# Reordering the start-up work (column shuffle, folding of the first norm into Q, K and V, zeroing of the stacked buffers) around the first two pipeline trips

A Trainium2 kernel in raw Bass, reviewed for correctness before it was run.

## The reference

~~~python
import numpy as np
import jax
import jax.numpy as jnp
def _softmax(x, axis=-1):
    return jax.nn.softmax(x, axis=axis)
def _gelu(x):
    return jax.nn.gelu(x, approximate=True)
def _silu(x):
    return jax.nn.silu(x)
def _sigmoid(x):
    return jax.nn.sigmoid(x)
def _layernorm(x, axis=-1, eps=1e-05):
    m = jnp.mean(x, axis=axis, keepdims=True)
    v = jnp.var(x, axis=axis, keepdims=True)
    return (x - m) / jnp.sqrt(v + eps)
def _scatter_add(tgt, idx, src, axis=0):
    return tgt.at[idx].add(src)
def _segment_sum(src, seg, n):
    return jax.ops.segment_sum(src, seg, n)
kernel_name = 'mk_xattn_seq_d1_seqx_r4_f74cc1'
def setup_inputs(seed: int=0):
    np.random.seed(seed)
    _w = jnp.asarray
    def _rec_inputs():
        import jax
        import jax.numpy as jnp
        _rk = jax.random.key(seed)
        x = 7.22e-05 + 1 * jax.random.normal(jax.random.fold_in(_rk, 1), (128, 128, 256), jnp.float32)
        _lenS = 128 - jax.random.randint(jax.random.fold_in(_rk, 7), (128,), 0, max(1, 128 // 4) + 1, jnp.int32)
        _lenS2 = 128 - jax.random.randint(jax.random.fold_in(_rk, 8), (128,), 0, max(1, 128 // 4) + 1, jnp.int32)
        _ctx_1024P = jax.random.normal(jax.random.fold_in(_rk, 11), (128, 16, 256), jnp.float32)
        _ctx_1024c = jax.random.dirichlet(jax.random.fold_in(_rk, 511), 0.3 * jnp.ones((16,), jnp.float32), (128, 128))
        _ctx_1024t = jnp.einsum('bsk,bkd->bsd', _ctx_1024c, _ctx_1024P)
        _ctx_1024t = _ctx_1024t * jax.lax.rsqrt(jnp.mean(jnp.square(_ctx_1024t)) + 1e-12) * 0.953939
        ctx_1024 = 4.13588e-05 + 0.999923 * (_ctx_1024t + 0.3 * jax.random.normal(jax.random.fold_in(_rk, 611), (128, 128, 256), jnp.float32))
        _validS = jnp.arange(128)[None, :] < _lenS[:, None]
        _validS2 = jnp.arange(128)[None, :] < _lenS2[:, None]
        _causal = jnp.tril(jnp.ones((128, 128), dtype=bool))
        mask_BxSxS2_fk0 = jnp.where(jnp.broadcast_to(_validS2[:, None, :], (128, 128, 128)), 0.0, 1.0).astype(jnp.float32)
        return (x, ctx_1024, mask_BxSxS2_fk0)
    x, ctx_1024, mask_BxSxS2_fk0 = _rec_inputs()
    def _L0_xattn_setup():
        import jax, jax.numpy as jnp
        import numpy as np
        import math
        B, S, D, H, FF = (4, 512, 256, 16, 1024)
        HD = D // H
        EPS = 1e-05
        def _layer_norm(x, g, b):
            m = jnp.mean(x, axis=-1, keepdims=True)
            v = jnp.mean((x - m) ** 2, axis=-1, keepdims=True)
            return (x - m) * jax.lax.rsqrt(v + EPS) * g + b
        def _self_attn(x, mask, Wq, bq, Wk, bk, Wv, bv, Wo, bo):
            b, s, d = x.shape
            q = (x @ Wq.T + bq).reshape(b, s, H, HD)
            k = (x @ Wk.T + bk).reshape(b, s, H, HD)
            v = (x @ Wv.T + bv).reshape(b, s, H, HD)
            score = jnp.einsum('bshd,bthd->bhst', q, k) / math.sqrt(HD)
            score = score + (1.0 - mask[:, None, :, :]) * -1000000000.0
            p = jax.nn.softmax(score, axis=-1)
            o = jnp.einsum('bhst,bthd->bshd', p, v).reshape(b, s, d)
            return o @ Wo.T + bo
        key = jax.random.key(seed)
        ks = jax.random.split(key, 16)
        sd = 0.02
        inp = {'tgt': jax.random.normal(ks[0], (B, S, D), jnp.float32), 'memory': jax.random.normal(ks[1], (B, S, D), jnp.float32), 'mask': jnp.broadcast_to(jnp.tril(jnp.ones((S, S), jnp.float32)), (B, S, S)), 'Wq': jax.random.normal(ks[2], (D, D), jnp.float32) * sd, 'bq': jnp.zeros((D,), jnp.float32), 'Wk': jax.random.normal(ks[3], (D, D), jnp.float32) * sd, 'bk': jnp.zeros((D,), jnp.float32), 'Wv': jax.random.normal(ks[4], (D, D), jnp.float32) * sd, 'bv': jnp.zeros((D,), jnp.float32), 'Wo': jax.random.normal(ks[5], (D, D), jnp.float32) * sd, 'bo': jnp.zeros((D,), jnp.float32), 'Wg': jax.random.normal(ks[6], (D, D), jnp.float32) * sd, 'bg': jnp.zeros((D,), jnp.float32), 'W1': jax.random.normal(ks[7], (FF, D), jnp.float32) * sd, 'b1': jnp.zeros((FF,), jnp.float32), 'W2': jax.random.normal(ks[8], (D, FF), jnp.float32) * sd, 'b2': jnp.zeros((D,), jnp.float32), 'g1': jnp.ones((D,), jnp.float32), 'be1': jnp.zeros((D,), jnp.float32), 'g2': jnp.ones((D,), jnp.float32), 'be2': jnp.zeros((D,), jnp.float32)}
        return inp
    _L0_xattn_all = _L0_xattn_setup()
    _L0_xattn_in = {k: v for k, v in _L0_xattn_all.items() if k in ('Wq', 'bq', 'Wk', 'bk', 'Wv', 'bv', 'Wo', 'bo', 'Wg', 'bg', 'W1', 'b1', 'W2', 'b2', 'g1', 'be1', 'g2', 'be2')}
    del _L0_xattn_all
    return {'x': x, 'ctx_1024': ctx_1024, 'mask_BxSxS2_fk0': mask_BxSxS2_fk0, 'L0_xattn_Wq': _L0_xattn_in['Wq'], 'L0_xattn_bq': _L0_xattn_in['bq'], 'L0_xattn_Wk': _L0_xattn_in['Wk'], 'L0_xattn_bk': _L0_xattn_in['bk'], 'L0_xattn_Wv': _L0_xattn_in['Wv'], 'L0_xattn_bv': _L0_xattn_in['bv'], 'L0_xattn_Wo': _L0_xattn_in['Wo'], 'L0_xattn_bo': _L0_xattn_in['bo'], 'L0_xattn_Wg': _L0_xattn_in['Wg'], 'L0_xattn_bg': _L0_xattn_in['bg'], 'L0_xattn_W1': _L0_xattn_in['W1'], 'L0_xattn_b1': _L0_xattn_in['b1'], 'L0_xattn_W2': _L0_xattn_in['W2'], 'L0_xattn_b2': _L0_xattn_in['b2'], 'L0_xattn_g1': _L0_xattn_in['g1'], 'L0_xattn_be1': _L0_xattn_in['be1'], 'L0_xattn_g2': _L0_xattn_in['g2'], 'L0_xattn_be2': _L0_xattn_in['be2']}
def reference(x, ctx_1024, mask_BxSxS2_fk0, L0_xattn_Wq, L0_xattn_bq, L0_xattn_Wk, L0_xattn_bk, L0_xattn_Wv, L0_xattn_bv, L0_xattn_Wo, L0_xattn_bo, L0_xattn_Wg, L0_xattn_bg, L0_xattn_W1, L0_xattn_b1, L0_xattn_W2, L0_xattn_b2, L0_xattn_g1, L0_xattn_be1, L0_xattn_g2, L0_xattn_be2):
    import jax
    import jax.numpy as jnp
    def _L0_xattn_ref(tgt, memory, mask, Wq, bq, Wk, bk, Wv, bv, Wo, bo, Wg, bg, W1, b1, W2, b2, g1, be1, g2, be2):
        import jax, jax.numpy as jnp
        import numpy as np
        import math
        B, S, D, H, FF = (4, 512, 256, 16, 1024)
        HD = D // H
        EPS = 1e-05
        def _layer_norm(x, g, b):
            m = jnp.mean(x, axis=-1, keepdims=True)
            v = jnp.mean((x - m) ** 2, axis=-1, keepdims=True)
            return (x - m) * jax.lax.rsqrt(v + EPS) * g + b
        def _self_attn(x, mask, Wq, bq, Wk, bk, Wv, bv, Wo, bo):
            b, s, d = x.shape
            q = (x @ Wq.T + bq).reshape(b, s, H, HD)
            k = (x @ Wk.T + bk).reshape(b, s, H, HD)
            v = (x @ Wv.T + bv).reshape(b, s, H, HD)
            score = jnp.einsum('bshd,bthd->bhst', q, k) / math.sqrt(HD)
            score = score + (1.0 - mask[:, None, :, :]) * -1000000000.0
            p = jax.nn.softmax(score, axis=-1)
            o = jnp.einsum('bhst,bthd->bshd', p, v).reshape(b, s, d)
            return o @ Wo.T + bo
        tgt1 = _layer_norm(tgt, g1, be1)
        tgt = tgt + _self_attn(tgt1, mask, Wq, bq, Wk, bk, Wv, bv, Wo, bo)
        tgt = tgt + (memory @ Wg.T + bg)
        tgt1 = _layer_norm(tgt, g2, be2)
        ff = jax.nn.relu(tgt1 @ W1.T + b1) @ W2.T + b2
        return tgt + ff
    x = _L0_xattn_ref(x, ctx_1024, mask_BxSxS2_fk0, L0_xattn_Wq, L0_xattn_bq, L0_xattn_Wk, L0_xattn_bk, L0_xattn_Wv, L0_xattn_bv, L0_xattn_Wo, L0_xattn_bo, L0_xattn_Wg, L0_xattn_bg, L0_xattn_W1, L0_xattn_b1, L0_xattn_W2, L0_xattn_b2, L0_xattn_g1, L0_xattn_be1, L0_xattn_g2, L0_xattn_be2)
    return x
_drawn_inputs = setup_inputs
def setup_inputs(seed=0):
    import zlib
    import numpy as np
    out = dict(_drawn_inputs(seed))
    spreads = {'L0_xattn_bq': (0.0, 0.8),
     'L0_xattn_bk': (0.0, 0.8),
     'L0_xattn_bv': (0.0, 0.1),
     'L0_xattn_bo': (0.0, 0.1),
     'L0_xattn_bg': (0.0, 0.1),
     'L0_xattn_b1': (0.0, 0.1),
     'L0_xattn_b2': (0.0, 0.1),
     'L0_xattn_g1': (1.0, 0.6),
     'L0_xattn_be1': (0.0, 0.8),
     'L0_xattn_g2': (1.0, 0.6),
     'L0_xattn_be2': (0.0, 0.591)}
    factors = {'L0_xattn_Wq': 8.0, 'L0_xattn_Wk': 8.0}
    for name, (base, spread) in spreads.items():
        noise = np.random.default_rng([zlib.crc32(name.encode()), seed]).standard_normal(out[name].shape)
        drawn = base * np.exp(spread * noise) if base else spread * noise
        out[name] = jnp.asarray(drawn.astype(out[name].dtype))
    for name, factor in factors.items():
        out[name] = (out[name] * factor).astype(out[name].dtype)
    return out
~~~

## The kernel before

This version passed the check below.

Parts that the change does not touch are left out, as marked.

~~~python
from contextlib import ExitStack
import concourse.bass as bass
from concourse import mybir
ALU = mybir.AluOpType
ACT = mybir.ActivationFunctionType
F32 = mybir.dt.float32
F32R = mybir.dt.float32r
P = 128
EPS = 1e-5
MASKED = 1e9
HIGHEST = 3.0e38
TICKS = 13
SCORE_TICKS = {2: 3, 3: 4, 5: 5, 6: 6, 7: 7}
UP_TICKS = (0, 2, 4, 7)
HIDDEN_TICKS = (1, 3, 5, 8)
RELU_TICKS = (0, 3, 5, 7)
DOWN_TICKS = (9, 10, 11, 12)
EXP_TICKS = (0, 1, 2, 3, 5, 6, 7, 9)
INVERT_TICKS = (5, 9)
TURN_TICKS = (3, 4, 5, 7, 9, 10, 12)
VECTORS = (("g1", 2), ("be1", 2), ("g2", 2), ("be2", 2), ("bq", 2), ("bk", 2), ("b1", 8), ("even_odd", 2))
def later(g):
    return not (isinstance(g, int) and g == 0)
def is_at(i, n):
    return isinstance(i, int) and i == n
def head_of(c, h):
    return 8 * (h // 2) + 2 * c + h % 2
def xattn_block(nc, x, memory, mask, wqT, wkT, wvT, woT, wgT, w1T, w2T,
                vectors, rows, identity, out):
    B, S, D = x.shape
    FF = w1T.shape[1]
    H = 16
    HD = D // H
    GB = 2
    GROUPS = B // GB
    ROWS = GB * S
    KT = D // P
    FT = FF // P
    CH = 4
    CPB = H // CH
    CHUNKS = GB * CPB
    HJ = FT // 2
    HALF = CPB * HD
# ... lines 44 to 48 left out
    with ExitStack() as ctx:
        def sb(name, shape, dt=F32):
            return ctx.enter_context(nc.sbuf_tensor(name, shape, dt))
        def bank(name):
            return ctx.enter_context(nc.psum_tensor(name, [P, 512], F32))
        def sem(name):
            return ctx.enter_context(nc.semaphore(name))
# ... lines 56 to 74 left out
        w1, w2 = tiles("1", KT), tiles("2", FT)
        x_in = sb("x_in", [P, GB, D])
        stats1, mv1 = sb("stats1", [P, GB, 6]), sb("mv1", [P, GB, 2])
        var1, var2 = sb("var1", [P, GB]), sb("var2", [P, GB])
        xhat = sb("xhat", [P, GB, D])
        xT = [sb("xT_hi", [P, KT, ROWS], F32R), sb("xT_lo", [P, KT, ROWS], F32R)]
        q = [sb("q_hi", [P, KT, ROWS], F32R), sb("q_lo", [P, KT, ROWS], F32R)]
# ... lines 82 to 99 left out
        stats2, mv2 = sb("stats2", [P, GB, 6]), sb("mv2", [P, GB, 2])
        rstd1, rstd2 = sb("rstd1", [P, GB]), sb("rstd2", [P, GB])
        one = sb("one", [P, H])
        eps, minus_half = sb("eps", [P, GB]), sb("minus_half", [P, GB])
# ... lines 104 to 122 left out
        rows_summed, constants_set = sem("rows_summed"), sem("constants_set")
        shift_ready, shift_added = sem("shift_ready"), sem("shift_added")
        pads_set, be1w_set = sem("pads_set"), sem("be1w_set")
        x_loaded, mem_loaded, mask_loaded = sem("x_loaded"), sem("mem_loaded"), sem("mask_loaded")
        xres_loaded, y_stored = sem("xres_loaded"), sem("y_stored")
        ln1_stats, ln1_mean, ln1_var, ln1_rstd, ln1_ready = (
            sem(f"ln1_{n}") for n in ("stats", "mean", "var", "rstd", "ready"))
        x_turned, x_hi, x_split = sem("x_turned"), sem("x_hi"), sem("x_split")
        q_ready, q_high, q_split = sem("q_ready"), sem("q_high"), sem("q_split")
        k_ready, k_high, k_split = sem("k_ready"), sem("k_high"), sem("k_split")
        zeros_set = sem("zeros_set")
        q_stacked, k_stacked = sem("q_stacked"), sem("k_stacked")
        v_ready, values_set, bias_ready = sem("v_ready"), sem("values_set"), sem("bias_ready")
# ... lines 136 to 149 left out
        def stages_before(i):
            if isinstance(i, int):
                return min(max(i + 1, 0), GROUPS), min(max(i - 1, 0), GROUPS)
            return i + 1, i - 1
        def run(eng, iteration, ahead=2, after_first=None, after_second=None):
            def peeled(i):
                iteration(i, *(0 <= g < GROUPS for g in (i + 2, i + 1, i, i - 1, i - 2)))
            for i in range(-2, GROUPS + 2):
                peeled(i)
                if i == -2 and after_first is not None:
                    after_first()
                if i == -1 and after_second is not None:
                    after_second()
        SETUP = {"q": (wqT, KT), "k": (wkT, KT), "v": (wvT, KT), "o": (woT, KT), "g": (wgT, KT),
                 "1": (w1T, KT), "2": (w2T, FT)}
        SPLIT_AT = {n: j + 1 for j, n in enumerate(SETUP)}
        SHIFTED = "qkv1"
        SHIFTS_AT = {"q": ffn_ps[:, 0:KT], "k": score_ps[0][:, 0:KT], "v": score_ps[1][:, 0:D],
                     "1": value_ps[:, 0:FT]}
        TERMS = 3
        by_chunk = {name: hid[:, n].rearrange("p j r -> p (j r)") for n, name in enumerate("qk")}
        def raw(name):
            if name in by_chunk:
# ... lines 173 to 183 left out
        def _(sp):
            def load_weight(name):
                src, k = SETUP[name]
                sp.dma_start(loaded(name).rearrange("p (k n) -> p k n", k=k),
                             src.rearrange("(k p) n -> p k n", p=P)).then_inc(weight_loaded[name], 16)
            sp.dma_start(x_in[:], x_rows[0]).then_inc(x_loaded, 16)
            sp.dma_start(vec[:], vectors).then_inc(vec_loaded, 16)
            first = VECTORS[0][1] + VECTORS[1][1] + VECTORS[2][1] + VECTORS[3][1]
            sp.dma_start(qk_bias[:], vectors[:, first:first + 2 * KT].rearrange("(r x) n -> x r n", r=CPB)
                         ).then_inc(bias_loaded, 16)
            load_weight("q")
            sp.dma_start(ident[:], identity).then_inc(ident_loaded, 16)
            load_weight("k")
            load_weight("v")
            sp.dma_start(row[:].rearrange("p n d -> p (n d)"),
                         rows.rearrange("(a d) -> a d", a=1).broadcast_to([P, 4 * D])
                         ).then_inc(row_loaded, 16)
            sp.dma_start(mask_in[:], mask_rows[0]).then_inc(mask_loaded, 16)
            load_weight("o")
            load_weight("g")
            sp.dma_start(mem_in[:], mem_cols[0]).then_inc(mem_loaded, 16)
            sp.dma_start(x_res[:], x_rows[0]).then_inc(xres_loaded, 16)
            load_weight("1")
            load_weight("2")
            def known(i, low, high):
                return not isinstance(i, int) or low <= i < high
            def iteration(i, norm, front, attn_, out_, ffn):
                if front:
                    g = i + 1
                    if g < 2:
                        sp.wait_ge(zeros_set, 4)
                    else:
                        sp.wait_ge(scores_ready, CHUNKS * (g - 1))
                    sp.wait_ge(q_split, g + 1)
                    for j, high_low in enumerate((1, 0, 0)):
                        sp.dma_start(q_stack[g % 2][32 * j:32 * j + 32].bitcast(F32),
                                     q[high_low][:].bitcast(F32)).then_inc(q_stacked, 16)
                    sp.wait_ge(k_split, g + 1)
                    for e in range(2):
                        for j, high_low in enumerate((0, 1, 0)):
                            to = 32 * j + HD * e
                            sp.dma_start(k_stack[g % 2][to:to + HD, :, e].bitcast(F32),
                                         kk[high_low][HALF * e:HALF * (e + 1)].bitcast(F32)
                                         ).then_inc(k_stacked, 16)
                    if known(i, 1, GROUPS):
                        sp.wait_ge(mem_split, i)
                        sp.dma_start(mem_in[:], mem_cols[i]).then_inc(mem_loaded, 16)
                if is_at(i, GROUPS - 1):
                    sp.wait_ge(mem_split, i)
                    sp.dma_start(mem_in[:], mem_cols[i]).then_inc(mem_loaded, 16)
                if known(i, 1, GROUPS):
                    sp.wait_ge(resid_ready, i)
                    sp.dma_start(x_res[:], x_rows[i]).then_inc(xres_loaded, 16)
                if known(i, -1, GROUPS - 2):
                    sp.wait_ge(bias_ready, i + 2)
                    sp.dma_start(mask_in[:], mask_rows[i + 2]).then_inc(mask_loaded, 16)
                if known(i, -2, GROUPS - 3):
                    sp.wait_ge(ln1_ready, i + 3)
                    sp.dma_start(x_in[:], x_rows[i + 3]).then_inc(x_loaded, 16)
                if ffn:
                    sp.wait_ge(y_summed, i - 1)
                    sp.dma_start(out_rows[i - 2], y[:]).then_inc(y_stored, 16)
            run(sp, iteration, ahead=3)
            sp.wait_ge(y_stored, 16 * GROUPS)
        @block.scalar
        def _(act):
# ... lines 250 to 273 left out
            def copy_inverses(g):
# ... lines 275 to 277 left out
                act.activation(inv[:].rearrange("p k r -> p (k r)"), turn_ps[0][:, :], ACT.Copy
                               ).then_inc(inv_copied, 1)
            def iteration(i, norm, front, attn_, out_, ffn):
                for t in range(TICKS):
                    if out_ and t == 0:
# ... lines 283 to 285 left out
                    if front and t == 0:
                        g = i + 1
                        split_high(by_tile[1], xT[0], x_turned, g + 1, v_ready,
                                   g if later(g) else None, x_hi)
                    if attn_ and t == EXP_TICKS[0]:
                        exponentials(i, 0)
                    if is_at(i, 2) and t == 0:
                        act.wait_ge(shift_added, 4)
                    if attn_ and t == 7:
                        copy_turned(i, TURN_TICKS.index(t))
# ... lines 296 to 310 left out
                    if front and t == 2:
                        g = i + 1
                        if not later(g):
                            act.wait_ge(shift_added, 2)
                        act.wait_ge(q_ready, g + 1)
                        if later(g):
# ... lines 317 to 332 left out
            def high_parts():
                for n, name in enumerate("og12"):
# ... lines 335 to 342 left out
                    act.activation(weights[name][0][:], raw(name), ACT.Copy).then_inc(weights_hi, 1)
            run(act, iteration, after_second=high_parts)
        @block.vector
        def _(dve):
            dve.memset(v_pad[:], 0.0).then_inc(pads_set, 1)
            dve.wait_ge(vec_loaded, 16)
            dve.wait_ge(pads_set, 1)
            def set_columns(name):
                dve.wait_ge(weight_loaded[name], 16)
                dve.tensor_copy(raw(name).rearrange("p (t x r) -> p t x r", t=2 * KT, r=CPB),
                                loaded(name).rearrange("p (t r x) -> p t x r", t=2 * KT, r=CPB)
                                ).then_inc(columns_set, 1)
            def add_shift(name):
# ... lines 356 to 361 left out
                add = dve.tensor_tensor(dst, SHIFTS_AT[name], dst, ALU.add)
                if name != "q":
                    add.then_inc(shift_added, 1)
                    return
                add.then_inc(folded, 1)
                dve.wait_ge(folded, 1)
                dve.tensor_scalar(bqc, bqc, -HD ** -0.5, None, ALU.mult).then_inc(shift_added, 1)
            def low_part(name):
                dve.tensor_tensor(weights[name][1][:], raw(name), weights[name][0][:], ALU.subtract
                                  ).then_inc(split_lo, 1)
            def fold_and_split(name):
                if name in by_chunk:
                    dve.wait_ge(columns_set, SHIFTED.index(name) + 1)
                dve.wait_ge(weight_loaded[name], 16)
                add_shift(name)
                view = raw(name).rearrange("p (k n) -> p k n", k=KT)
                for j in range(KT):
                    last = dve.tensor_scalar(view[:, j, :], view[:, j, :], g1c[:, j:j + 1],
                                             -HD ** -0.5 if name == "q" else 1.0, ALU.mult, ALU.mult)
                last.then_inc(folded, 1)
                n = SHIFTED.index(name)
                dve.wait_ge(folded, n + 2)
                dve.tensor_copy(weights[name][0][:], raw(name)).then_inc(split_hi, 1)
                dve.wait_ge(split_hi, n + 1)
                low_part(name)
            def keys_and_values():
                fold_and_split("k")
                fold_and_split("v")
            def low_parts():
                dve.tensor_tensor(bow, bow, bgw, ALU.add).then_inc(rows_summed, 1)
                add_shift("1")
                for n, name in enumerate("og12"):
                    dve.wait_ge(weights_hi, n + 1)
                    low_part(name)
            def layer_norm_stats(g, src, stats, mv, rstd_done, stats_done, mean_done):
                for b in range(GB):
                    last = dve.bn_stats(stats[:, b, :], src[:, b, :])
                last.then_inc(stats_done, 1)
                dve.wait_ge(pads_set, 1)
                dve.wait_ge(stats_done, g + 1)
                if later(g):
                    dve.wait_ge(rstd_done, g)
                for b in range(GB):
                    last = dve.bn_aggr(mv[:, b, :], stats[:, b, :])
                last.then_inc(mean_done, 1)
            def layer_norm_apply(g, src, mv, rstd, rstd_done, dst, free, done):
                dve.wait_ge(rstd_done, g + 1)
                if later(g):
                    dve.wait_ge(free, g)
                for b in range(GB):
                    last = dve.tensor_scalar(dst[:, b, :], src[:, b, :], mv[:, b, 0:1],
                                             rstd[:, b:b + 1], ALU.subtract, ALU.mult)
                last.then_inc(done, 1)
# ... lines 415 to 434 left out
            def iteration(i, norm, front, attn_, out_, ffn):
                for t in range(TICKS):
# ... lines 437 to 473 left out
                        set_values(i, 1)
                    if attn_ and t in INVERT_TICKS:
                        invert_sums(i, INVERT_TICKS.index(t))
                    if norm and t == 5:
                        dve.wait_ge(x_loaded, 16 * (i + 3))
                        layer_norm_stats(i + 2, x_in, stats1, mv1, ln1_rstd, ln1_stats, ln1_mean)
                    if out_ and t == 8:
                        layer_norm_apply(i - 1, resid, mv2, rstd2, ln2_rstd, xhat2, z_turned, ln2_ready)
                    if out_ and t == 2:
                        g = i - 1
                        dve.wait_ge(attended, GB * (g + 1))
                        dve.wait_ge(inv_copied, g + 1)
                        if later(g):
                            dve.wait_ge(attnT_split, g)
                        dve.tensor_tensor(attn[:], value_tiles, inv[:], ALU.mult).then_inc(attn_ready, 1)
                        dve.wait_ge(attn_ready, g + 1)
                        if later(g):
                            dve.wait_ge(proj_ready, g)
                        dve.tensor_copy(attnT[0][:], attn[:]).then_inc(attnT_hi, 1)
                    if ffn and t in HIDDEN_TICKS:
                        g, n = i - 2, HIDDEN_TICKS.index(t)
                        dve.wait_ge(hid_relu, HJ * g + n + 1)
                        if n == 0 and later(g):
                            dve.wait_ge(down_ready, g)
                        dve.tensor_copy(hT[0][:, 2 * n:2 * n + 2, :], hid[:, n % 2]).then_inc(hid_hi, 1)
                    if is_at(i, -1) and t == 3:
                        dve.wait_ge(shift_added, 3)
                    if out_ and t == 3:
                        split_low(attn[:], attnT, attnT_hi, i, attnT_split)
                    if front and t == 3:
                        g = i + 1
                        dve.wait_ge(q_high, g + 1)
                        for k in range(KT):
                            last = dve.scalar_tensor_tensor(
                                out=q[1][:, k, :], in0=by_tile[1][:, k, :], scalar=bqc[:, k:k + 1],
                                in1=q[0][:, k, :], op0=ALU.add, op1=ALU.subtract)
                        last.then_inc(q_split, 1)
                    if front and t == 5:
                        g = i + 1
                        dve.wait_ge(k_high, g + 1)
                        for k in range(KT):
                            last = dve.scalar_tensor_tensor(
                                out=kk[1][:, k, :], in0=by_tile[0][:, k, :], scalar=bkc[:, k:k + 1],
                                in1=kk[0][:, k, :], op0=ALU.add, op1=ALU.subtract)
                        last.then_inc(k_split, 1)
                    if front and t == 10:
                        set_values(i + 1, 0)
                    if front and t == 9:
                        if later(i + 1):
                            dve.wait_ge(scores_masked, CHUNKS * (i + 1))
                        dve.wait_ge(mask_loaded, 16 * (i + 2))
                        dve.tensor_scalar(mask_bias[:], mask_in[:], 1.0, -MASKED, ALU.subtract, ALU.mult
                                          ).then_inc(bias_ready, 1)
                    if is_at(i, -2) and t == 10:
                        set_columns("k")
                        fold_and_split("q")
                    if norm and t == 10:
                        layer_norm_apply(i + 2, x_in, mv1, rstd1, ln1_rstd, xhat, x_turned, ln1_ready)
            set_columns("q")
            run(dve, iteration, after_first=keys_and_values, after_second=low_parts)
        @block.gpsimd
        def _(pool):
            pool.memset(eps[:], EPS).then_inc(constants_set, 1)
            pool.memset(minus_half[:], -0.5).then_inc(constants_set, 1)
            pool.memset(one[:], 1.0).then_inc(constants_set, 1)
            pool.wait_ge(constants_set, 3)
            for n in range(2):
                pool.memset(q_stack[n][96:P].rearrange("p r k n -> p (r k n)").bitcast(F32), 0.0
                            ).then_inc(zeros_set, 1)
                pool.wait_ge(zeros_set, 2 * n + 1)
                pool.memset(k_stack[n][:].rearrange("p r e k s -> p (r e k s)").bitcast(F32), 0.0
                            ).then_inc(zeros_set, 1)
                pool.wait_ge(zeros_set, 2 * n + 2)
            def inverse_root(g, mv, var, rstd, mean_done, var_done, ready, done):
                pool.wait_ge(mean_done, g + 1)
                if later(g):
                    pool.wait_ge(ready, g)
                pool.tensor_tensor(var[:], mv[:, :, 1], eps[:], ALU.add).then_inc(var_done, 1)
                pool.wait_ge(var_done, g + 1)
                pool.tensor_tensor(rstd[:], var[:], minus_half[:], ALU.pow).then_inc(done, 1)
            def spread_inverses(g, b):
                pool.wait_ge(sums_inverted, GB * g + b + 1)
                if later(g):
                    pool.wait_ge(inv_turned, g)
                pool.tensor_tensor(inv_rows[:, b].rearrange("p k (h d) -> p (k h) d", d=HD),
                                   sum_inv[:, b].rearrange("p k c e -> p (k c e)").unsqueeze(2)
                                   .broadcast_to([P, H, HD]),
                                   one[:, :].unsqueeze(2).broadcast_to([P, H, HD]), ALU.mult
                                   ).then_inc(inv_spread, 1)
            def split_low(src, halves, high, count, done):
                pool.wait_ge(high, count)
                pool.tensor_tensor(halves[1], src, halves[0], ALU.subtract).then_inc(done, 1)
            def iteration(i, norm, front, attn_, out_, ffn):
                for t in range(TICKS):
                    if ffn and t in HIDDEN_TICKS:
                        g, n = i - 2, HIDDEN_TICKS.index(t)
                        if n == 0 and later(g):
                            pool.wait_ge(down_ready, g)
                        split_low(hid[:, n % 2], [h[:, 2 * n:2 * n + 2, :] for h in hT], hid_hi,
                                  HJ * g + n + 1, hid_split)
# ... lines 574 to 577 left out
                    if out_ and t == 2:
                        g = i - 1
                        pool.wait_ge(mem_loaded, 16 * (g + 1))
                        if later(g):
                            pool.wait_ge(proj_ready, g)
                        pool.tensor_tensor(memT[0][:], mem_in[:],
                                           one[:, 0:1].unsqueeze(2).broadcast_to([P, KT, ROWS]), ALU.mult
                                           ).then_inc(mem_hi, 1)
                        split_low(mem_in[:], [m[:] for m in memT], mem_hi, g + 1, mem_split)
                    if out_ and t == 7:
                        inverse_root(i - 1, mv2, var2, rstd2, ln2_mean, ln2_var, ln2_ready, ln2_rstd)
                    if norm and t == 8:
                        inverse_root(i + 2, mv1, var1, rstd1, ln1_mean, ln1_var, ln1_ready, ln1_rstd)
                    if out_ and t == 6:
                        if is_at(i, 1):
                            pool.wait_ge(rows_summed, 1)
                        pool.wait_ge(xres_loaded, 16 * i)
                        pool.tensor_tensor(x_res[:], x_res[:],
                                           bow[:, :].unsqueeze(1).broadcast_to([P, GB, D]),
                                           ALU.add).then_inc(xres_biased, 1)
                    if ffn and t == 0:
                        g = i - 2
                        pool.wait_ge(resid_ready, g + 1)
                        if later(g):
                            pool.wait_ge(y_summed, g)
                        pool.tensor_tensor(resid_b2[:], resid[:],
                                           b2w[:, :].unsqueeze(1).broadcast_to([P, GB, D]),
                                           ALU.add).then_inc(resid_biased, 1)
            run(pool, iteration)
        @block.tensor
        def _(pe):
            def shift_product(name):
                k = KT
                src, shift = SETUP[name][0], (be2c if name == "1" else be1c)
                view = raw(name).rearrange("p (k n) -> p k n", k=k)
                dst = SHIFTS_AT[name]
                if name in by_chunk:
                    pe.wait_ge(columns_set, SHIFTED.index(name) + 1)
                pe.wait_ge(weight_loaded[name], 16)
                if name == "v":
                    pe.wait_ge(be1w_set, 1)
                    for j in range(k):
                        last = pe.matmul(dst, be1w[:, j, :], view[:, j, :],
                                         start=(j == 0), stop=(j == k - 1))
                else:
                    for m in range(src.shape[1] // P):
                        for j in range(k):
                            last = pe.matmul(dst[:, m:m + 1], view[:, j, m * P:(m + 1) * P],
                                             shift[:, j:j + 1], start=(j == 0), stop=(j == k - 1))
                last.then_inc(shift_ready, 1)
            def product(dst, pairs, start=True, stop=True, **more):
                n = len(pairs)
                for j, (lhs, rhs) in enumerate(pairs):
                    pe.matmul(dst, lhs[1], rhs[0], start=start and j == 0, stop=False, **more)
# ... lines 632 to 636 left out
            ALL = slice(None)
            def seq(b):
                return slice(b * S, (b + 1) * S)
            def turn(dst, src):
                for k in range(KT):
                    for b in range(GB):
                        last = pe.transpose(dst[:, k, seq(b)], src[:, b, k * P:(k + 1) * P], ident[:])
                return last
            def up(i, t):
                g, n = i - 2, UP_TICKS.index(t)
                if is_at(i, 2) and n == 0:
                    pe.wait_ge(split_lo, SPLIT_AT["2"])
                if n == 0:
                    pe.wait_ge(z_split, g + 1)
                    if later(g):
                        pe.wait_ge(y_summed, g)
                else:
                    pe.wait_ge(hid_relu, HJ * g + n)
                for j in range(2):
                    f = 2 * n + j
                    last = product(ffn_ps[:, j * ROWS:(j + 1) * ROWS],
                                   [(cut(w1, ALL, k, slice(f * P, (f + 1) * P)), cut(zT, ALL, k))
                                    for k in range(KT)])
                last.then_inc(hid_ready, 1)
            def scores_of(i, n):
                b, c = divmod(n, CPB)
                if b == 0:
                    if c == 0:
                        pe.wait_ge(q_stacked, 16 * TERMS * (i + 1))
                        pe.wait_ge(k_stacked, 16 * 2 * TERMS * (i + 1))
                if n >= 2 or later(i):
                    pe.wait_ge(scores_masked, CHUNKS * i + n - 1)
                for k in range(KT):
                    last = pe.matmul(score_ps[n % 2][:, k * 2 * S:(k + 1) * 2 * S],
                                     q_stack[i % 2][:, c, k, seq(b)],
                                     k_stack[i % 2][:, c, :, GB * k + b, :],
                                     start=True, stop=True)
                last.then_inc(scores_ready, 1)
            def turn_chunk(g, k):
                pe.wait_ge(exps_ready, CHUNKS * g + k + 1)
                if k == 0 and later(g):
                    pe.wait_ge(inv_copied, g)
                if k >= 2 or later(g):
                    pe.wait_ge(probs_copied, CHUNKS * g + k - 1)
                for h in range(CH):
                    last = pe.transpose(turn_ps[k % 2][:, h * S:(h + 1) * S], scores[:, k, h, :],
                                        ident[:])
                last.then_inc(probs_turned, 1)
            def turn_inverses(g):
                pe.wait_ge(inv_spread, GB * (g + 1))
                pe.wait_ge(probs_copied, CHUNKS * g + CHUNKS - 1)
                for k in range(KT):
                    for b in range(GB):
                        last = pe.transpose(turn_ps[0][:, k * ROWS + b * S:k * ROWS + (b + 1) * S],
# ... lines 691 to 706 left out
            def iteration(i, norm, front, attn_, out_, ffn):
                fronts, outs = stages_before(i)
                for t in range(TICKS):
# ... lines 710 to 720 left out
                        turn_inverses(i - 1)
                    if front and t == 0:
                        pe.wait_ge(ln1_ready, i + 2)
                        if not isinstance(i, int) or outs > 0:
                            pe.wait_ge(z_split, outs)
                        turn(by_tile[1], xhat).then_inc(x_turned, 1)
                    if ffn and t in UP_TICKS:
                        up(i, t)
                    if attn_ and t == 1:
                        scores_of(i, 2)
                    if out_ and t == 1:
                        values_of(i - 1, 1)
                    if front and t in (1, 3):
                        which = t // 2
                        if which == 0:
                            pe.wait_ge(x_split, i + 2)
                        elif fronts > 0:
                            pe.wait_ge(values_set, GB * fronts)
                        if is_at(i, -1):
                            pe.wait_ge(split_lo, SPLIT_AT["qk"[which]])
                        for m in range(KT):
                            last = product(by_tile[1 - which][:, m, :],
                                           [(cut((wq, wk)[which], ALL, k, slice(m * P, (m + 1) * P)),
                                             cut(xT, ALL, k)) for k in range(KT)])
                        last.then_inc((q_ready, k_ready)[which], 1)
                    if out_ and t in (5, 6):
                        b = t - 5
                        if is_at(i, 1) and b == 0:
                            pe.wait_ge(split_lo, SPLIT_AT["g"])
                        if b == 0:
                            pe.wait_ge(attnT_split, i)
                            if front:
                                pe.wait_ge(q_split, i + 2)
                            elif outs > 0:
                                pe.wait_ge(z_split, outs)
                            pe.wait_ge(mem_split, i)
                        last = product(by_seq[1][:, b, :],
                                       [(cut(attnT, ALL, k, seq(b)), cut(wo, ALL, k)) for k in range(KT)]
                                       + [(cut(memT, ALL, k, seq(b)), cut(wg, ALL, k)) for k in range(KT)])
                        if b == GB - 1:
                            last.then_inc(proj_ready, 1)
                    if front and t == 8:
                        if is_at(i, -1):
                            pe.wait_ge(split_lo, SPLIT_AT["v"])
                        pe.wait_ge(k_split, i + 2)
                        for b in range(GB):
                            last = product(by_seq[0][:, b, :],
                                           [(cut(xT, ALL, k, seq(b)), cut(wv, ALL, k)) for k in range(KT)])
                        last.then_inc(v_ready, 1)
                    if out_ and t == 12:
                        pe.wait_ge(ln2_ready, i)
                        pe.wait_ge(resid_ready, i)
                        turn(by_tile[1], xhat2).then_inc(z_turned, 1)
                    if ffn and t in DOWN_TICKS:
                        g, part = i - 2, DOWN_TICKS.index(t)
                        if part == 0:
                            pe.wait_ge(hid_relu, HJ * g + HJ)
                        pe.wait_ge(hid_split, HJ * g + part + 1)
                        for f in range(2 * part, 2 * part + 2):
                            for b in range(GB):
                                last = product(ffn_ps[:, b * D:(b + 1) * D],
                                               [(cut(hT, ALL, f, seq(b)), cut(w2, ALL, f))],
                                               start=(f == 0 and b == 0), stop=(f == FT - 1),
                                               skip_group_check=True)
                        if part == HJ - 1:
                            last.then_inc(down_ready, 1)
            pe.wait_ge(vec_loaded, 16)
            for name in "qkv":
                shift_product(name)
            pe.wait_ge(ident_loaded, 16)
            pe.wait_ge(zeros_set, 4)
            run(pe, iteration, after_second=lambda: shift_product("1"))
def kernel(**inputs):
    import numpy as np
    import concourse.bacc as bacc
    from concourse.bass_utils import run_bass_kernel_spmd
    nc = bacc.Bacc("TRN2", target_bir_lowering=False, num_devices=1)
    arrays, args = {}, []
    def give(name, a):
        arrays[name] = np.ascontiguousarray(a)
        args.append(nc.dram_tensor(name, arrays[name].shape, mybir.dt.from_np(arrays[name].dtype),
                                   kind="ExternalInput").ap())
    give("x_dram", inputs["x"])
    give("memory_dram", np.asarray(inputs["ctx_1024"]).reshape(-1, inputs["ctx_1024"].shape[-1]).T)
    give("mask_dram", inputs["mask_BxSxS2_fk0"])
    for n in ("Wq", "Wk", "Wv", "Wo", "Wg", "W1", "W2"):
        wT = np.asarray(inputs[f"L0_xattn_{n}"]).T
        give(f"{n}T_dram", wT)
    rows = np.arange(P) // 16 % 2
    vectors = {"even_odd": np.stack([rows == 0, rows == 1], axis=1).astype(np.float32)}
    for n, cols in VECTORS[:-1]:
        vectors[n] = np.asarray(inputs[f"L0_xattn_{n}"]).reshape(cols, P).T
    give("vectors_dram", np.concatenate([vectors[n] for n, _ in VECTORS], axis=1))
    give("rows_dram", np.concatenate([np.asarray(inputs[f"L0_xattn_{n}"]) for n in ("bv", "bo", "bg", "b2")]))
    give("identity_dram", np.eye(P, dtype=np.float32))
    shape = tuple(inputs["x"].shape)
    args.append(nc.dram_tensor("out_dram", shape, F32, kind="ExternalOutput").ap())
# ... lines 818 to 821 left out
~~~

## The change

The change shortens the pipeline fill. The vector engine takes the first tile's norm statistics before it shuffles and folds weights. The K and V folds move into trip -1, close to where their products are needed, and the tensor engine forms V's shift product only after the first K product. GpSimd zeroes each pair of stacked Q/K buffers after the corresponding early inverse root, so that the root is not queued behind large memsets. The waits on `zeros_set` become one per buffer pair.

~~~diff
--- before.py
+++ after.py
@@ -210,9 +210,9 @@
             def iteration(i, norm, front, attn_, out_, ffn):
                 if front:
                     g = i + 1
                     if g < 2:
-                        sp.wait_ge(zeros_set, 4)
+                        sp.wait_ge(zeros_set, 2 * g + 2)
                     else:
                         sp.wait_ge(scores_ready, CHUNKS * (g - 1))
                     sp.wait_ge(q_split, g + 1)
                     for j, high_low in enumerate((1, 0, 0)):
@@ -383,11 +383,8 @@
                 dve.wait_ge(folded, n + 2)
                 dve.tensor_copy(weights[name][0][:], raw(name)).then_inc(split_hi, 1)
                 dve.wait_ge(split_hi, n + 1)
                 low_part(name)
-            def keys_and_values():
-                fold_and_split("k")
-                fold_and_split("v")
             def low_parts():
                 dve.tensor_tensor(bow, bow, bgw, ALU.add).then_inc(rows_summed, 1)
                 add_shift("1")
                 for n, name in enumerate("og12"):
@@ -495,9 +492,13 @@
                         dve.wait_ge(hid_relu, HJ * g + n + 1)
                         if n == 0 and later(g):
                             dve.wait_ge(down_ready, g)
                         dve.tensor_copy(hT[0][:, 2 * n:2 * n + 2, :], hid[:, n % 2]).then_inc(hid_hi, 1)
-                    if is_at(i, -1) and t == 3:
+                    if is_at(i, -1) and t == 1:
+                        fold_and_split("k")
+                        dve.wait_ge(shift_added, 2)
+                    if is_at(i, -1) and t == 6:
+                        fold_and_split("v")
                         dve.wait_ge(shift_added, 3)
                     if out_ and t == 3:
                         split_low(attn[:], attnT, attnT_hi, i, attnT_split)
                     if front and t == 3:
@@ -523,22 +524,23 @@
                             dve.wait_ge(scores_masked, CHUNKS * (i + 1))
                         dve.wait_ge(mask_loaded, 16 * (i + 2))
                         dve.tensor_scalar(mask_bias[:], mask_in[:], 1.0, -MASKED, ALU.subtract, ALU.mult
                                           ).then_inc(bias_ready, 1)
-                    if is_at(i, -2) and t == 10:
+                    if is_at(i, -2) and t == 6:
+                        set_columns("q")
+                    if norm and t == 10:
+                        layer_norm_apply(i + 2, x_in, mv1, rstd1, ln1_rstd, xhat, x_turned, ln1_ready)
+                    if is_at(i, -2) and t == 11:
                         set_columns("k")
                         fold_and_split("q")
-                    if norm and t == 10:
-                        layer_norm_apply(i + 2, x_in, mv1, rstd1, ln1_rstd, xhat, x_turned, ln1_ready)
-            set_columns("q")
-            run(dve, iteration, after_first=keys_and_values, after_second=low_parts)
+            run(dve, iteration, after_second=low_parts)
         @block.gpsimd
         def _(pool):
             pool.memset(eps[:], EPS).then_inc(constants_set, 1)
             pool.memset(minus_half[:], -0.5).then_inc(constants_set, 1)
             pool.memset(one[:], 1.0).then_inc(constants_set, 1)
             pool.wait_ge(constants_set, 3)
-            for n in range(2):
+            def set_zeros(n):
                 pool.memset(q_stack[n][96:P].rearrange("p r k n -> p (r k n)").bitcast(F32), 0.0
                             ).then_inc(zeros_set, 1)
                 pool.wait_ge(zeros_set, 2 * n + 1)
                 pool.memset(k_stack[n][:].rearrange("p r e k s -> p (r e k s)").bitcast(F32), 0.0
@@ -602,9 +604,9 @@
                             pool.wait_ge(y_summed, g)
                         pool.tensor_tensor(resid_b2[:], resid[:],
                                            b2w[:, :].unsqueeze(1).broadcast_to([P, GB, D]),
                                            ALU.add).then_inc(resid_biased, 1)
-            run(pool, iteration)
+            run(pool, iteration, after_first=lambda: set_zeros(0), after_second=lambda: set_zeros(1))
         @block.tensor
         def _(pe):
             def shift_product(name):
                 k = KT
@@ -661,8 +663,10 @@
             def scores_of(i, n):
                 b, c = divmod(n, CPB)
                 if b == 0:
                     if c == 0:
+                        if i < 2:
+                            pe.wait_ge(zeros_set, 2 * i + 2)
                         pe.wait_ge(q_stacked, 16 * TERMS * (i + 1))
                         pe.wait_ge(k_stacked, 16 * 2 * TERMS * (i + 1))
                 if n >= 2 or later(i):
                     pe.wait_ge(scores_masked, CHUNKS * i + n - 1)
@@ -742,8 +746,10 @@
                             last = product(by_tile[1 - which][:, m, :],
                                            [(cut((wq, wk)[which], ALL, k, slice(m * P, (m + 1) * P)),
                                              cut(xT, ALL, k)) for k in range(KT)])
                         last.then_inc((q_ready, k_ready)[which], 1)
+                        if is_at(i, -1) and which == 1:
+                            shift_product("v")
                     if out_ and t in (5, 6):
                         b = t - 5
                         if is_at(i, 1) and b == 0:
                             pe.wait_ge(split_lo, SPLIT_AT["g"])
@@ -784,12 +790,11 @@
                                                skip_group_check=True)
                         if part == HJ - 1:
                             last.then_inc(down_ready, 1)
             pe.wait_ge(vec_loaded, 16)
-            for name in "qkv":
+            for name in "qk":
                 shift_product(name)
             pe.wait_ge(ident_loaded, 16)
-            pe.wait_ge(zeros_set, 4)
             run(pe, iteration, after_second=lambda: shift_product("1"))
 def kernel(**inputs):
     import numpy as np
     import concourse.bacc as bacc
~~~

## The check

The check is the build for the chip, then a run in the instruction-level simulator with its race detector on. The run must end, and the outputs must be finite and agree with the reference within bounds. The ways it can end:

A. it passes
B. a data race: two accesses to the same memory (SBUF, PSUM or DRAM) that nothing orders, a PSUM bank conflict among them
C. a semaphore race: a wait that different increments can meet, or an increment or clear that is not ordered with a wait and can change what the wait sees
D. deadlock or hang: instructions wait on each other for ever, whether the build finds the cycle, the simulator stops, or the run times out
E. NaN or inf turns up in an output or on the way
F. wrong values: finite, but they differ from the reference by more than the check allows
G. a read of memory that was never written or still holds another tile's data, or an access out of bounds
H. the build refuses the kernel: no space, an operand or instruction that the hardware rules do not allow, or a check of the builder such as low-precision accumulation
I. the chip stops the program with an error

## The review, before the run

**Zeroed stacks (least similar to before).** Pool now runs `set_zeros(0)` after trip -2 and `set_zeros(1)` after trip -1, so `zeros_set` reaches 2 and then 4.
- SP overwrites `k_stack[g % 2]` after `sp.wait_ge(zeros_set, 2 * g + 2)`. That is 2 for g=0 and 4 for g=1.
- For g≥2 SP waits on `scores_ready`, as before.
- PE lost its blanket wait of 4. It regains `pe.wait_ge(zeros_set, 2 * i + 2)` in `scores_of` at n=0, for i=0 and 1. This covers rows 96 to 127 of `q_stack`, which only the memset writes.
- Only Pool increments the semaphore, and it waits after each memset, so the values 2 and 4 are unambiguous.

**Pool cycles.** `set_zeros(0)` follows `inverse_root(0)`, which needs only DVE's statistics in trip -2. `set_zeros(1)` follows `inverse_root(1)`. That needs `ln1_mean` 2 from DVE in trip -1 at t=5, which needs `x_loaded` 32. SP issues that load in trip -2 after `ln1_ready` 1. None of this waits on `zeros_set` 4, so there is no loop.

**DVE against PE at start.**
- PE's q shift waits for `columns_set` 1 (DVE trip -2, t=6). Its k shift waits for `columns_set` 2 (t=11, issued before `fold_and_split("q")`).
- DVE then needs the q shift, which PE can produce by then.
- DVE's t=5 and t=10 norm work depends only on Pool and DMA.

**Trip -1 in order.**
1. PE turns xhat. DVE at t=1 folds k, which needs only the k shift from PE's prologue. `split_lo` becomes 2 and `shift_added` 2.
2. ACT at t=2 waits `shift_added` 2, which DVE reaches without needing `q_high`.
3. PE at t=3 waits `split_lo` 2, forms K, and then runs `shift_product("v")`.
4. DVE passes `q_high` (t=3) and `k_high` (t=5), then folds v at t=6.
5. PE at t=8 waits `split_lo` 3 and `k_split` 1.

Every wait points to work already issued, so no cycle forms.

**Counts.** The order of the setup steps is unchanged on each engine: q, k, v, then "1". `folded` still goes 1, 2, 3, 4 against waits of 1 and `n + 2`. `split_hi`, `split_lo` and `shift_ready` keep their meanings.

**PSUM.**
- V's shift goes to `score_ps[1]`, which is not used before the first scores.
- The Trainium skill's PSUM page says a first matmul clears accumulation bits only over its own bank and quadrants. The late product therefore cannot disturb K's finished group in `by_tile[0]`.
- DVE reads the shift in `add_shift("v")`, before v's `split_lo` increment, and PE waits for 3 at t=8. `scores_of(0, 1)` has no `scores_masked` wait, so this t=8 wait is what protects the bank. The score call itself is in omitted lines, but it needs stacked Q and K and serves the next trip, so it should lie after t=8.
- `score_ps[0]` is protected in the same way by `split_lo` 2 at t=3.

**Biases.** `bqc` and `bkc` are read by ACT and by DVE's t=3 and t=5 splits after `shift_added` 2. V's row bias is first needed in `set_values` at t=10, after `dve.wait_ge(shift_added, 3)` at t=6. The old single wait on 3 is properly split.

**In-place fold of v.** PE reads `raw("v")` unscaled. DVE should scale it only after `shift_ready` 3, inside the unchanged `add_shift`, whose wait lines are omitted.

**Numerics.** The formulas and operands are unchanged.

**Least trusted place.** The later life of `be1w` and the loaded V weights deserves the least trust. PE now reads both in trip -1 at t=3, after `xT`, and possibly `q`, have been written. If either shares storage with a buffer written early in trip -1, this would be a race. Their allocation is omitted. The visible sharing is `hid` for q and k, which the feed-forward stage first uses in trip 2, so that sharing is safe.

Chances: A 86%, B 6%, C 1%, D 3%, E 0.5%, F 1.5%, G 1%, H 0.5%, I 0.5%.

Forecast: A.

## The result

The version failed with a data race.

~~~text
RaceCondition: Serialization hazard (Pool instruction with Q7 core 6 writing SBUF partitions 96-111 then Pool instruction with Q7 core 0 writing SBUF partitions 96-111): the earlier instruction is Pool instruction #10 and engine Pool is only synchronized with Pool instructions through #9 when the current instruction issues; two Q7 cores both reading, or both writing, the same 16 SBUF partitions at the same time can corrupt data and hang the Pool engine (seen on trn2 hardware). Make the Pool engine wait for the earlier instruction's completion before it issues the current one.
Earlier instruction:
I-16303 :  PL TensorTensor wait:S[ln1_var]>=1 out=[dt.float32@rstd1_set:[[2, 128], [1, 2]]] in=[dt.float32@var1_set:[[2, 128], [1, 2]], dt.float32@minus_half_set:[[2, 128], [1, 2]]] op=AluOpType.pow  update:S[ln1_rstd]++1
Current instruction:
I-16304 :  PL Memset out=[dt.float32@q_stack0_set+196608:[[2048, 32], [1, 2048]]] mode=Const constant=0  update:S[zeros_set]++1
~~~

## The repair

A later version passed the same check. Against the failing version:

~~~diff
--- before.py
+++ after.py
@@ -534,18 +534,19 @@
                         fold_and_split("q")
             run(dve, iteration, after_second=low_parts)
         @block.gpsimd
         def _(pool):
             pool.memset(eps[:], EPS).then_inc(constants_set, 1)
             pool.memset(minus_half[:], -0.5).then_inc(constants_set, 1)
             pool.memset(one[:], 1.0).then_inc(constants_set, 1)
             pool.wait_ge(constants_set, 3)
             def set_zeros(n):
+                pool.wait_ge(ln1_rstd, n + 1)
                 pool.memset(q_stack[n][96:P].rearrange("p r k n -> p (r k n)").bitcast(F32), 0.0
                             ).then_inc(zeros_set, 1)
                 pool.wait_ge(zeros_set, 2 * n + 1)
                 pool.memset(k_stack[n][:].rearrange("p r e k s -> p (r e k s)").bitcast(F32), 0.0
                             ).then_inc(zeros_set, 1)
                 pool.wait_ge(zeros_set, 2 * n + 2)
             def inverse_root(g, mv, var, rstd, mean_done, var_done, ready, done):
                 pool.wait_ge(mean_done, g + 1)
                 if later(g):
~~~

## Why

The fault is on the GpSimd (Pool) queue, in what now stands directly in front of the first memset of `set_zeros`. The two instructions in the message do not touch the same bytes. One writes `rstd1`, the other `q_stack0`. The objection is that two different Q7 cores write the same 16 partitions with nothing ordering them.

The order on Pool, from the code:
1. In trip -2 only `norm` is true, so `inverse_root(0, ...)` runs at t=8. It issues an add that increments `ln1_var`, then `pool.wait_ge(var_done, g + 1)`, then the `ALU.pow` into `rstd[:]` with `.then_inc(done, 1)`. This is the message's earlier instruction. Its `wait:S[ln1_var]>=1` gives g=0, and its output spans 128 partitions.
2. Nothing on Pool waits for that pow before the memset. `ln1_rstd` is incremented for the vector engine's use.
3. After trip -2, `run` calls `after_first`, which is `set_zeros(0)`. Its first statement is `pool.memset(q_stack[n][96:P]...)`, 32 partitions starting at 96. This is the current instruction.

The message gives partitions 96-111 to core 6 for the 128-partition pow and to core 0 for the memset. So the tool counts cores from the instruction's start partition: a full-height operand puts channels 96-111 on core 6, and an operand starting at 96 puts its first 16 channels on core 0. Core 0 can finish its small share of the pow and begin the memset while core 6 is still writing. The last completion Pool has seen is the add's, through `ln1_var`, which fits "only synchronized with Pool instructions through #9".

In the printed code, the previous version had a wait at every such change of height. `pool.wait_ge(constants_set, 3)` stood between the full-height constants and the first `q_stack` memset. `pool.wait_ge(zeros_set, 2 * n + 1)` stood between the 32-partition memset and the full `k_stack` memset. `pool.wait_ge(zeros_set, 2 * n + 2)` stood between `k_stack[0]` and `q_stack[1]`. Moving the body to the ends of trips -2 and -1 kept those lines but gave each `q_stack` memset a new neighbour, the pow, with no wait between them.

The repair is the one line `pool.wait_ge(ln1_rstd, n + 1)`. For n=0 it waits for 1, the pow of g=0. For n=1 it waits for 2, the pow of g=1, issued in trip -1 at t=8. Pool itself issues both increments earlier in its own queue, so the wait cannot block on a later instruction. It waits for completion, which is the order the message asks for. It is therefore a cure and not a way round the detector.

The same gap existed in front of `set_zeros(1)`. By the code it was the same hazard, but the failing run stopped at the first one, so the second was not reported.

The rest of the change is unrelated to this failure: the moved folds of K and V, the late `shift_product("v")`, the `set_columns` order, and the per-pair `zeros_set` waits on SP and PE. All of it is unchanged in the version that passed.

Two things are not settled: whether the cores would really overlap for a pow this short, and how the tool numbers Pool instructions. The explanation uses the printed waits and tensor names, not the count.

## On a chip

The tool message says that two Q7 cores both writing the same 16 partitions at once can corrupt data and hang the Pool engine, "seen on trn2 hardware", so harm on a chip is possible; nothing shown says how often this pair would overlap. The Trainium skill's GPSIMD page supports the missing order (consecutive Pool instructions are no barrier between Q7 cores) but measures only reads of partitions another core wrote. Its fixed ownership of 16 partitions per core differs from the message, which has core 0 writing partitions 96-111, so the write-against-write harm rests on the message alone.

## The review in hindsight

The review forecast A and gave B 6%. The race it named was possible shared storage of `be1w` or the V weights, which was not the cause.

It had the right pair of neighbours in view: "`set_zeros(0)` follows `inverse_root(0)`, which needs only DVE's statistics in trip -2." That sentence was used only to rule out a cycle. It took Pool's program order as enough between the pow and the memset and never asked what Pool had seen complete.

Another step is true as written but stopped short: "it waits after each memset, so the values 2 and 4 are unambiguous." The waits inside `set_zeros` were read as bookkeeping for a semaphore value. `pool.wait_ge(zeros_set, 2 * n + 1)` makes Pool wait on itself between writes to two unrelated buffers. Data flow does not explain that; ordering the cores does. `pool.wait_ge(constants_set, 3)` is a weaker hint, because Pool also reads those constants later.

The code showed the gap: `q_stack[n][96:P]` is the one visible Pool operand that does not start at partition 0, and `inverse_root` ends in `.then_inc(done, 1)` with no Pool wait after it. The GPSIMD page warns that consecutive Pool instructions are no barrier, though its core mapping would not by itself have predicted core 0 on partitions 96-111.

## What to carry to other kernels

This check comes on top of the waits that the data needs. Disjoint bytes do not settle it: the check objects to two Q7 cores both writing, or both reading, the same 16 partitions with nothing ordering them, even when the tensors are unrelated. An engine's wait on its own semaphore between unrelated writes can be a guard for its neighbours, and a move can leave the guard in place while changing the neighbour.
